# A change to a kernel

A Trainium2 kernel in raw Bass. Each change is traced through the code before it is run; then its result is given, and at the end why.

## The inputs

The reference program's inputs, by name, type and shape:

~~~text
x: float32 [128, 64, 512]
adj: bool [128, 64, 64]
L0_gnn_ln1_g: float32 [512]
L0_gnn_ln1_b: float32 [512]
L0_gnn_ln2_g: float32 [512]
L0_gnn_ln2_b: float32 [512]
L0_gnn_Wq: float32 [512, 512]
L0_gnn_bq: float32 [512]
L0_gnn_Wk: float32 [512, 512]
L0_gnn_bk: float32 [512]
L0_gnn_Wv: float32 [512, 512]
L0_gnn_bv: float32 [512]
L0_gnn_Wo: float32 [512, 512]
L0_gnn_bo: float32 [512]
L0_gnn_W1: float32 [512, 2048]
L0_gnn_b1: float32 [2048]
L0_gnn_W2: float32 [2048, 512]
L0_gnn_b2: float32 [512]
~~~

## The kernel

This version passes the check below. Parts that the changes do not touch are left out, as marked.

~~~python
from contextlib import ExitStack
import concourse.bass as bass
from concourse import mybir
F32 = mybir.dt.float32
F32R = mybir.dt.float32r
U8 = mybir.dt.uint8
ALU = mybir.AluOpType
ACT = mybir.ActivationFunctionType
AX = mybir.AxisListType
P = 128
GRAPHS, NODES, HID = 128, 64, 512
HEADS = 8
HD = HID // HEADS
FF = 4 * HID
TOKENS = GRAPHS * NODES
KC = HID // P
FC = FF // P
TILES = 4
GT = TILES * P
NG = TOKENS // GT
EPS = 1e-5
SCALE = HD ** -0.5
NEG = -1.0e9 / SCALE
UNITS = 3 * KC
ORDER = [("S", 0), ("U", 0), ("U", 1), ("S", 1), ("U", 2), ("P", 0), ("U", 3), ("S", 2), ("O", 0), ("U", 4),
         ("P", 1), ("U", 5), ("S", 3), ("W", 0), ("U", 6), ("O", 1), ("P", 2), ("U", 7), ("W", 1), ("O", 2),
         ("U", 8), ("P", 3), ("U", 9), ("W", 2), ("O", 3), ("U", 10), ("U", 11), ("W", 3)]
FIRST_UNITS = [3 * m + which for which in range(3) for m in range(KC)]
LATE_UNITS = [3 * t + 2 for t in range(TILES)]
LAST_ORDER = [("S", 0), ("L", 2), ("S", 1), ("L", 5), ("P", 0), ("S", 2), ("L", 8), ("O", 0), ("P", 1), ("S", 3),
              ("L", 11), ("O", 1), ("W", 0), ("P", 2), ("W", 1), ("O", 2), ("P", 3), ("M", 0), ("M", 1),
              ("W", 2), ("M", 2), ("M", 3), ("O", 3), ("F", 0), ("W", 3)]
LIN = 4
WCH = 8
PIECES = [(1, 0)] + [p for c in range(1, WCH) for p in ((1, c), (2, c - 1))] + [(2, WCH - 1)]
RAW = 2
BLK = 32
QUADS = P // BLK
HR = 4
LAG = 2
def kinds_of(g):
    if not isinstance(g, int):
        return "SPOWUN"
    return ("SPOW" if g >= 0 else "") + ("U" if 0 <= g + 1 < NG else "") + ("N" if 0 <= g < NG - 2 else "")
def order_of(g):
    if isinstance(g, int) and g < 0:
        return [("U", j) for j in FIRST_UNITS if g == -1] + [("T", k) for k in range(KC)]
    if is_last(g):
        return LAST_ORDER
    late = LATE_UNITS if isinstance(g, int) and g == NG - 2 else []
    return [(k, n) for k, n in ORDER if k in kinds_of(g) and not (k == "U" and n in late)]
def units_through(g, j):
    order = FIRST_UNITS if is_first(g) else list(range(UNITS))
    if is_last(g):
        order = [i for i in order if i not in LATE_UNITS] + LATE_UNITS
    return UNITS * g + order.index(j) + 1
def lin_uses(g):
    return [(g, k, n) for k, n in order_of(g) if k in "UTOWL"]
def ring_place(g, kind, n):
    if isinstance(g, int):
        uses = [u for i in range(-2, g + 1) for u in lin_uses(i)]
        at = uses.index((g, kind, n))
        return at % LIN, uses[at - LIN] if at >= LIN else None
    uses = lin_uses(g)
    at = [u[1:] for u in uses].index((kind, n))
    assert len(uses) % LIN == 0 and len(lin_uses(-2) + lin_uses(-1) + lin_uses(0)) % LIN == 0
    return at % LIN, uses[at - LIN] if at >= LIN else (g - 1, *uses[at - LIN][1:])
def bank_of(g, kind, n):
    return ring_place(g, kind, n)[0]
def wait(eng, sem, value):
    if not isinstance(value, int) or value > 0:
        eng.wait_ge(sem, value)
def is_first(g):
    return isinstance(g, int) and g == 0
def is_last(g):
    return isinstance(g, int) and g == NG - 1
def wait_apart(eng, sem, value, passed):
    wait(eng, sem, value)
    if not isinstance(value, int):
        eng.sem_inc(passed, 1)
def split3(pe, out, lhs, rhs, first, last):
    pe.matmul(out, lhs[1], rhs[0], start=first, stop=False)
    pe.matmul(out, lhs[0], rhs[1], start=False, stop=False)
    return pe.matmul(out, lhs[0], rhs[0], start=False, stop=last)
def adj_layer(nc, x_dram, adj, ln1_g, ln1_b, ln2_g, ln2_b, wq, bq, wk, bk, wv, bv, wo, bo, w1, b1, w2, b2, out_dram):
    x1_dram = nc.dram_tensor("x1_scratch", (TOKENS, HID), F32, kind="Internal").ap()
# ... lines 87 to 91 left out
    with ctx:
        def placer(stack):
            return lambda name, shape, dt=F32: stack.enter_context(nc.sbuf_tensor(name, shape, dt))
        def sem(name):
            return ctx.enter_context(nc.semaphore(name))
        sb = placer(ctx)
        ident = sb("ident", [P, P])
        minus_half = sb("minus_half", [P, TILES])
        cols = sb("cols", [P, 4, KC])
        mlp_cols = sb("mlp_cols", [P, 2, KC])
        b1_cols = sb("b1_cols", [P, FC])
# ... lines 103 to 105 left out
        rstd = sb("rstd", [P, TILES])
        row_max = sb("row_max", [P, HEADS])
        row_sum = sb("row_sum", [P, HEADS])
        row_inv = sb("row_inv", [P, HEADS])
        start = nc.sbuf_base
        with ExitStack() as phase:
            sb = placer(phase)
            wqkv_hi, wqkv_lo = ([sb(f"w{c}_{s}", [P, KC, HID], F32R) for c in "qkv"] for s in ("hi", "lo"))
            nxT_hi = sb("nxT_hi", [P, KC, GT], F32R)
            nxT_lo = sb("nxT_lo", [P, KC, GT], F32R)
            z1T = sb("z1T", [P, KC, GT])
            x = [sb(f"x{i}", [P, TILES, HID]) for i in range(2)]
            qT0 = sb("qT0", [P, KC, GT])
            kT0 = sb("kT0", [P, TILES, KC, 2, 2, NODES])
            v0 = sb("v0", [P, TILES, HID])
            early_end = nc.sbuf_base
            wo_hi, wo_lo = (sb(f"wo_{s}", [P, KC, HID], F32R) for s in ("hi", "lo"))
            xres = sb("xres", [P, 2, HID])
            bv_all = sb("bv_all", [P, HID])
            bo_all = sb("bo_all", [P, HID])
            qT = [qT0, sb("qT1", [P, KC, GT])]
            kT = [kT0, sb("kT1", [P, TILES, KC, 2, 2, NODES])]
            v = [v0, sb("v1", [P, TILES, HID])]
            softmax = sb("softmax", [P, 2, 2, HEADS, NODES])
            scores, expd = softmax[:, 0], softmax[:, 1]
            prob = sb("prob", [P, 2, HEADS, NODES])
            probT = sb("probT", [P, 2, KC, 2, 2, NODES])
            attT_hi = sb("attT_hi", [P, 2, HID], F32R)
            attT_lo = sb("attT_lo", [P, 2, HID], F32R)
            mask = sb("mask", [P, 2, TILES, NODES], U8)
            w_hi, w_lo = wqkv_hi + [wo_hi], wqkv_lo + [wo_lo]
        with ExitStack() as phase:
            sb = placer(phase)
            assert nc.sbuf_base == start
            w1_hi, w1_lo = (sb(f"w1_{s}", [P, KC, FF], F32R) for s in ("hi", "lo"))
            mlp_nxT_hi = sb("mlp_nxT_hi", [P, KC, GT], F32R)
            mlp_nxT_lo = sb("mlp_nxT_lo", [P, KC, GT], F32R)
            z2T = sb("z2T", [P, KC, GT])
            x1_0 = sb("x1_0", [P, TILES, HID])
            zn = sb("zn", [P, TILES, HID])
            raw = sb("raw", [P, RAW, KC * FF // WCH])
            hT = sb("hT", [P, 2, GT])
            assert nc.sbuf_base <= early_end
            w2_hi, w2_lo = (sb(f"w2_{s}", [P, FC, HID], F32R) for s in ("hi", "lo"))
            x1 = [x1_0, sb("x1_1", [P, TILES, HID])]
            hT_hi = sb("hT_hi", [P, HR, GT], F32R)
            hT_lo = sb("hT_lo", [P, HR, GT], F32R)
            b2_all = sb("b2_all", [P, HID])
        with ExitStack() as phase:
            lin = [phase.enter_context(nc.psum_tensor(f"lin{i}", [P, GT], F32)) for i in range(LIN)]
            ps_scores = phase.enter_context(nc.psum_tensor("ps_scores", [P, 2, HEADS, NODES], F32))
            ps_probT = phase.enter_context(nc.psum_tensor("ps_probT", [P, 2, KC, P], F32))
        with ExitStack() as phase:
            ps_out = [phase.enter_context(nc.psum_tensor(f"ps_out{i}", [P, HID], F32)) for i in range(TILES)]
            ps_t = [phase.enter_context(nc.psum_tensor(f"ps_t{i}", [P, GT], F32)) for i in range(2)]
            ps_h = [phase.enter_context(nc.psum_tensor(f"ps_h{i}", [P, GT], F32)) for i in range(2)]
        raw_w = [qT[1][:, :, :], v[1][:, :, :], softmax.rearrange("p s b h n -> p (s b) (h n)"), qT[1][:, :, :]]
        x0_loaded = [sem(f"x0_loaded{t}") for t in range(TILES)]
        x_loaded = [sem(f"x_loaded{i}") for i in range(2)]
        mask_loaded = [sem(f"mask_loaded{i}") for i in range(2)]
        xres_loaded = [sem(f"xres_loaded{i}") for i in range(2)]
        x1_stored = [sem(f"x1_stored{i}") for i in range(2)]
        w_loaded, w_hi_done, w_lo_done = ([sem(f"w{c}_{s}") for c in "qkvo"] for s in ("loaded", "hi_done", "lo_done"))
        cols_loaded, rows_loaded, mlp_cols_loaded = sem("cols_loaded"), sem("rows_loaded"), sem("mlp_cols_loaded")
        filled, ident_done = sem("filled"), sem("ident_done")
        k_zeroed, probT_zeroed = sem("k_zeroed"), sem("probT_zeroed")
        stats_done, moments_done, var_done = sem("stats_done"), sem("moments_done"), sem("var_done")
        rstd_done, zn_done, t_done = sem("rstd_done"), sem("zn_done"), sem("t_done")
        z_transposed = sem("z_transposed")
        nx_done, nx_hi_done, nx_split = sem("nx_done"), sem("nx_hi_done"), sem("nx_split")
        u_done, q_done, k_done, v_done = sem("u_done"), sem("q_done"), sem("k_done"), sem("v_done")
        s_done, neg_filled, masked, max_done = sem("s_done"), sem("neg_filled"), sem("masked"), sem("max_done")
        shifted, exp_done, sum_done, inv_done = sem("shifted"), sem("exp_done"), sem("sum_done"), sem("inv_done")
        prob_done, pt_done, probT_done = sem("prob_done"), sem("pt_done"), sem("probT_done")
        o_done, att_hi_done, att_split = sem("o_done"), sem("att_hi_done"), sem("att_split")
        mask_passed, fill_passed, stats_passed = sem("mask_passed"), sem("fill_passed"), sem("stats_passed")
        proj_done, xres_biased, x1_done = sem("proj_done"), sem("xres_biased"), sem("x1_done")
        x1_loaded = [sem(f"x1_loaded{i}") for i in range(2)]
        out_stored = [sem(f"out_stored{i}") for i in range(2)]
        raw_loaded = [sem(f"raw_loaded{i}") for i in range(RAW)]
        b2_loaded = sem("b2_loaded")
        piece_hi, piece_lo = sem("piece_hi"), sem("piece_lo")
        mlp_stats_done, mlp_moments_done, mlp_var_done = (sem(f"mlp_{s}_done") for s in ("stats", "moments", "var"))
        mlp_rstd_done, mlp_zn_done, mlp_t_done = (sem(f"mlp_{s}_done") for s in ("rstd", "zn", "t"))
        mlp_nx_done, mlp_nx_hi_done, mlp_nx_split = sem("mlp_nx_done"), sem("mlp_nx_hi_done"), sem("mlp_nx_split")
        mlp_stats_passed, zn_passed, first_t_done = sem("mlp_stats_passed"), sem("zn_passed"), sem("first_t_done")
        up_done, gelu_done, h_hi_done = sem("up_done"), sem("gelu_done"), sem("h_hi_done")
        h_split, down_done, tile_summed = sem("h_split"), sem("down_done"), sem("tile_summed")
        x1_biased, out_done = sem("x1_biased"), sem("out_done")
        def piece_views(n):
            which, c = PIECES[n]
            per, rows, source, hi, lo = ((FF // WCH, KC, w1_cols, w1_hi, w1_lo) if which == 1 else
                                         (FC // WCH, FC // WCH, w2_rows, w2_hi, w2_lo))
            cut = slice(c * per, (c + 1) * per)
            cut = (slice(None), slice(None), cut) if which == 1 else (slice(None), cut)
            return raw[:, n % RAW, :].rearrange("p (c n) -> p c n", c=rows), source[cut], hi[cut], lo[cut]
        block = ctx.enter_context(nc.Block())
        @block.sync
        def _(sp):
            def load_x(g, par):
                if isinstance(g, int) and g < 4:
                    wait(sp, t_done, KC * (g - 1))
                else:
                    sp.wait_ge(z_transposed, g - 3)
                sp.dma_start(x[par][:, :, :], x_groups[g]).then_inc(x_loaded[par], 16)
            def load_mask(g, par):
                with nc.allow_non_contiguous_dma(reason="rows of 64 flags"):
                    sp.dma_start(mask[:, par], adj_groups[g]).then_inc(mask_loaded[par], 16)
            def load_xres(g, t):
                wait(sp, x1_stored[t % 2], 16 * (2 * g + t // 2))
                sp.dma_start(xres[:, t % 2], x_tiles[g * TILES + t]).then_inc(xres_loaded[t % 2], 16)
            def store_x1(g, t):
                sp.wait_ge(x1_done, TILES * g + t + 1)
                sp.dma_start(x1_tiles[g * TILES + t], xres[:, t % 2]).then_inc(x1_stored[t % 2], 16)
            def body(g, par):
                if not isinstance(g, int) or g + 3 < NG:
                    load_x(g + 3, 1 - par)
                if "U" in kinds_of(g):
                    load_mask(g + 1, 1 - par)
                load_xres(g, 0)
                load_xres(g, 1)
                if is_last(g):
                    sp.wait_ge(proj_done, TILES * g)
                    load_x1(0, 0)
                    for n in range(RAW):
                        load_piece(n)
                store_x1(g, 0)
                load_xres(g, 2)
                store_x1(g, 1)
                load_xres(g, 3)
                if is_last(g):
                    load_piece(RAW)
                store_x1(g, 2)
                store_x1(g, 3)
            def load_piece(n):
                wait(sp, piece_lo, n - RAW + 1)
                to, source, _, _ = piece_views(n)
                sp.dma_start(to, source).then_inc(raw_loaded[n % RAW], 16)
            def load_x1(g, par):
                wait(sp, out_stored[par], 32 * (g - par) if not isinstance(g, int) else 64 * (g // 2))
                sp.dma_start(x1[par][:, :, :], x1_groups[g]).then_inc(x1_loaded[par], 16)
            def mlp_body(g, par):
                if not isinstance(g, int) or g + 1 < NG:
                    load_x1(g + 1, 1 - par)
                if is_first(g):
                    for n in range(RAW + 2, len(PIECES)):
                        load_piece(n)
                for t in range(TILES):
                    sp.wait_ge(out_done, TILES * g + t + 1)
                    sp.dma_start(out_tiles[g * TILES + t], x1[par][:, t, :]).then_inc(out_stored[par], 16)
# ... lines 256 to 282 left out
        def _(pool):
            pool.memset(ident[:, :], 0.0).then_inc(filled, 1)
            pool.memset(minus_half[:, :], -0.5).then_inc(filled, 1)
            pool.wait_ge(filled, 2)
            pool.affine_select(out=ident[:, :], in_=ident[:, :], compare_op=ALU.not_equal, fill=1.0,
                               base=0, pattern=[[-1, P]], channel_multiplier=1).then_inc(ident_done, 1)
            def rstd_of(g):
                pool.wait_ge(var_done, g + 1)
                pool.tensor_tensor(rstd[:, :], var_eps[:, :], minus_half[:, :], ALU.pow).then_inc(rstd_done, 1)
            def fill_neg(g, t):
                wait_apart(pool, exp_done, TILES * g + t - 1, fill_passed)
                pool.memset(scores[:, t % 2], NEG).then_inc(neg_filled, 1)
            def bias_xres(g, t):
                pool.wait_ge(xres_loaded[t % 2], 16 * (2 * g + t // 2 + 1))
                pool.tensor_tensor(xres[:, t % 2], xres[:, t % 2], bo_all[:, :], ALU.add).then_inc(xres_biased, 1)
            def body(g):
                fill_neg(g, 0)
                fill_neg(g, 1)
                bias_xres(g, 0)
                bias_xres(g, 1)
                fill_neg(g, 2)
                if "N" in kinds_of(g):
                    rstd_of(g + 2)
                fill_neg(g, 3)
                if is_last(g):
                    mlp_rstd(0)
                    split_lo(0)
                    split_lo(1)
                bias_xres(g, 2)
                bias_xres(g, 3)
            def mlp_rstd(g):
                pool.wait_ge(mlp_var_done, g + 1)
                pool.tensor_tensor(rstd[:, :], var_eps[:, :], minus_half[:, :], ALU.pow).then_inc(mlp_rstd_done, 1)
            def bias_x1(g, par, t):
                pool.wait_ge(mlp_zn_done, TILES * g + t + 1)
                pool.tensor_tensor(x1[par][:, t, :], x1[par][:, t, :], b2_all[:, :], ALU.add).then_inc(x1_biased, 1)
            def split_lo(n):
                pool.wait_ge(piece_hi, n + 1)
                source, _, hi, lo = piece_views(n)
                pool.tensor_tensor(lo, source, hi.bitcast(F32), ALU.subtract).then_inc(piece_lo, 1)
            def mlp_ln(g, par):
                mlp_rstd(g)
                for t in range(TILES):
                    bias_x1(g, par, t)
            def zero_kT(par):
                pool.memset(kT[par][:, :, :, :, :, :], 0.0).then_inc(k_zeroed, 1)
            def weight_lo(i, part):
                pool.wait_ge(w_hi_done[i], 1)
                pool.tensor_tensor(w_lo[i][:, part, :], raw_w[i][:, part], w_hi[i][:, part, :].bitcast(F32),
                                   ALU.subtract).then_inc(w_lo_done[i], 1)
            zero_kT(0)
            rstd_of(0)
            weight_lo(0, slice(KC // 2, KC))
            weight_lo(1, slice(0, KC))
            zero_kT(1)
            for par in range(2):
                pool.memset(probT[:, par], 0.0).then_inc(probT_zeroed, 1)
            rstd_of(1)
            pool.wait_ge(rows_loaded, 16 * 2)
            pool.wait_ge(w_lo_done[2], 1)
            body(0)
            with pool.Fori(1, NG - 4, 2) as g:
                body(g)
                body(g + 1)
            for g in range(NG - 3, NG):
                body(g)
            for m in range(FC):
                if m + LAG < len(PIECES):
                    split_lo(m + LAG)
                if m == 3:
                    mlp_rstd(1)
                if m == 7:
                    pool.wait_ge(b2_loaded, 16)
                if 7 <= m < 7 + TILES:
                    bias_x1(0, 0, m - 7)
                if 11 <= m < 11 + TILES:
                    bias_x1(1, 1, m - 11)
            with pool.Fori(1, NG - 2, 2) as g:
                mlp_ln(g + 1, 0)
                mlp_ln(g + 2, 1)
        @block.scalar
        def _(act):
            with nc.allow_non_contiguous_dma(reason="one value per channel"):
                for i, b in enumerate((ln1_g, ln1_b, bq, bk)):
                    act.dma_start(cols[:, i], b.rearrange("(c p) -> p c", p=P)).then_inc(cols_loaded, 16)
            def weight_hi(i):
                act.wait_ge(w_loaded[i], 16)
                act.activation(w_hi[i][:, :, :], raw_w[i], ACT.Copy).then_inc(w_hi_done[i], 1)
            def affine(g, k):
                source = z1T[:, k]
                if isinstance(g, int) and g < 2:
                    source = lin[bank_of(g - 2, "T", k)][:, :]
                    act.wait_ge(t_done, KC * g + k + 1)
                    wait(act, nx_split, KC * (g - 1) + k + 1)
                else:
                    act.wait_ge(z_transposed, g - 1)
                act.activation(z1T[:, k], source, ACT.Identity, scale=cols[:, 0, k:k + 1],
                               bias=cols[:, 1, k:k + 1]).then_inc(nx_done, 1)
            def nx_hi(g, k):
                act.wait_ge(nx_done, KC * g + k + 1)
                act.wait_ge(u_done, UNITS * g)
                act.activation(nxT_hi[:, k], z1T[:, k], ACT.Copy).then_inc(nx_hi_done, 1)
            def take_q(g, par, m, bank):
                act.wait_ge(u_done, units_through(g, 3 * m))
                act.activation(qT[par][:, m, :], lin[bank][:, :], ACT.Identity,
                               bias=cols[:, 2, m:m + 1]).then_inc(q_done, 1)
            def take_k(g, par, m, bank):
                act.wait_ge(u_done, units_through(g, 3 * m + 1))
                for h in range(2):
                    rows = slice(h * HD, (h + 1) * HD)
                    act.activation(kT[par][rows, :, m, :, h, :],
                                   lin[bank][rows, :].rearrange("p (t a n) -> p t a n", a=2, n=NODES), ACT.Identity,
                                   bias=cols[rows, 3, m:m + 1]).then_inc(k_done, 1)
            def exponent(g, t):
                act.wait_ge(shifted, TILES * g + t + 1)
                wait(act, prob_done, TILES * g + t - 1)
                act.activation(expd[:, t % 2], scores[:, t % 2], ACT.Exp, scale=SCALE).then_inc(exp_done, 1)
            def take_probT(g, t):
                act.wait_ge(pt_done, TILES * g + t + 1)
                wait(act, o_done, TILES * g + t - 1)
                for h in range(2):
                    for a in range(2):
                        act.activation(probT[a * NODES:(a + 1) * NODES, t % 2, :, h, a, :],
                                       ps_probT[h * NODES:(h + 1) * NODES, t % 2, :, a * NODES:(a + 1) * NODES],
                                       ACT.Copy).then_inc(probT_done, 1)
            def att_hi(g, t):
                act.wait_ge(o_done, TILES * g + t + 1)
                wait(act, proj_done, TILES * g + t - 1)
                act.activation(attT_hi[:, t % 2], lin[bank_of(g, "O", t)][:, :], ACT.Copy)\
                   .then_inc(att_hi_done, 1)
            def body(g, par):
                def unit(j):
                    if "U" in kinds_of(g):
                        take = take_q if j % 3 == 0 else take_k
                        take(g + 1, 1 - par, j // 3, bank_of(g, "U", j))
                unit(0)
                exponent(g, 0)
                unit(1)
                exponent(g, 1)
                take_probT(g, 0)
                unit(3)
                exponent(g, 2)
                att_hi(g, 0)
                unit(4)
                take_probT(g, 1)
                exponent(g, 3)
                unit(6)
                att_hi(g, 1)
                take_probT(g, 2)
                unit(7)
                att_hi(g, 2)
                take_probT(g, 3)
                unit(9)
                att_hi(g, 3)
                unit(10)
                if "N" in kinds_of(g):
                    for k in range(KC):
                        affine(g + 2, k)
                    for k in range(KC):
                        nx_hi(g + 2, k)
# ... lines 443 to 461 left out
            def split_hi(n):
                act.wait_ge(raw_loaded[n % RAW], 16 * (n // RAW + 1))
                source, _, hi, _ = piece_views(n)
                act.activation(hi, source, ACT.Copy).then_inc(piece_hi, 1)
            def mlp_affine(g, k):
                if is_first(g):
                    act.wait_ge(first_t_done, k + 1)
                else:
                    act.wait_ge(mlp_t_done, g)
                act.activation(z2T[:, k], ps_t[k % 2][:, :] if is_first(g) else z2T[:, k], ACT.Identity,
                               scale=mlp_cols[:, 0, k:k + 1],
                               bias=mlp_cols[:, 1, k:k + 1]).then_inc(mlp_nx_done, 1)
            def mlp_body(g):
                for m in range(FC):
                    n = FC * g + m
                    act.wait_ge(up_done, n + 1)
                    wait(act, h_split, n - 1)
                    act.activation(hT[:, m % 2], ps_h[m % 2][:, :], ACT.Gelu,
                                   bias=b1_cols[:, m:m + 1]).then_inc(gelu_done, 1)
                    if is_first(g) and m == 0:
                        act.wait_ge(proj_done, TILES * NG)
                        act.wait_ge(x1_done, TILES * NG)
                    act.wait_ge(gelu_done, n + 1)
                    wait(act, down_done, n - HR + 1)
                    act.activation(hT_hi[:, m % HR], hT[:, m % 2], ACT.Copy).then_inc(h_hi_done, 1)
                    if is_first(g) and m + LAG < len(PIECES):
# ... lines 488 to 496 left out
            for k in range(KC):
                affine(0, k)
            weight_hi(1)
            act.dma_start(bv_all[:, :], bv.partition_broadcast(P)).then_inc(rows_loaded, 16)
            act.dma_start(bo_all[:, :], bo.partition_broadcast(P)).then_inc(rows_loaded, 16)
            with nc.allow_non_contiguous_dma(reason="one value per channel"):
                for to, b in ((mlp_cols[:, 0], ln2_g), (mlp_cols[:, 1], ln2_b), (b1_cols[:, :], b1)):
                    act.dma_start(to, b.rearrange("(c p) -> p c", p=P)).then_inc(mlp_cols_loaded, 16)
            weight_hi(2)
            for m in range(KC):
                take_q(0, 0, m, bank_of(-1, "U", 3 * m))
            weight_hi(3)
            act.wait_ge(k_zeroed, 1)
            for m in range(KC):
                take_k(0, 0, m, bank_of(-1, "U", 3 * m + 1))
            for k in range(KC):
                affine(1, k)
                nx_hi(1, k)
            for i in range(4):
                act.wait_ge(w_lo_done[i], 2 if i == 0 else 1)
            act.wait_ge(k_zeroed, 2)
            body(0, 0)
            with act.Fori(1, NG - 4, 2) as g:
                body(g, 1)
                body(g + 1, 0)
            for g in range(NG - 3, NG - 1):
                body(g, g % 2)
            last_body(NG - 1)
            mlp_body(0)
            with act.Fori(1, NG - 2, 2) as g:
                mlp_body(g)
                mlp_body(g + 1)
            mlp_body(NG - 1)
        @block.vector
        def _(dve):
            def weight_lo(i, part):
                dve.wait_ge(w_hi_done[i], 1)
                dve.tensor_tensor(w_lo[i][:, part, :], raw_w[i][:, part], w_hi[i][:, part, :].bitcast(F32),
                                  ALU.subtract).then_inc(w_lo_done[i], 1)
            def ln_stats(g, par, t):
                if is_first(g):
                    dve.wait_ge(x0_loaded[t], 16)
                elif t == 0:
                    dve.wait_ge(x_loaded[par], 8 * (g + par))
                dve.bn_stats(stats[:, t, :], x[par][:, t, :]).then_inc(stats_done, 1)
            def ln_var(g):
                wait_apart(dve, stats_done, TILES * (g + 1), stats_passed)
                for t in range(TILES):
                    dve.bn_aggr(moments[:, t, :], stats[:, t, :]).then_inc(moments_done, 1)
                dve.wait_ge(moments_done, TILES * (g + 1))
                dve.tensor_scalar(var_eps[:, :], moments[:, :, 1], EPS, None, ALU.add).then_inc(var_done, 1)
            def ln_norm(g, par, t):
                dve.wait_ge(rstd_done, g + 1)
                dve.tensor_scalar(x[par][:, t, :], x[par][:, t, :], moments[:, t, 0:1], rstd[:, t:t + 1],
                                  ALU.subtract, ALU.mult).then_inc(zn_done, 1)
            def blocks_transposed(to, source, i, j):
                tokens, channels = (slice(q * BLK, (q + 1) * BLK) for q in (i, j))
                return dve.transpose(to[channels, :, :].rearrange("p k (t n) -> p t k n", n=P)[:, :, :, tokens],
                                     source[tokens, :, :].rearrange("p t (k n) -> p t k n", n=P)[:, :, :, channels])
            def ln_transpose(g, par, first, last):
                for n in range(first, last):
                    if n == 0:
                        dve.wait_ge(nx_split, KC * g)
                        wait_apart(dve, zn_done, TILES * (g + 1), zn_passed)
                    ins = blocks_transposed(z1T, x[par], n // QUADS, n % QUADS)
                    if n == QUADS * QUADS - 1:
                        ins.then_inc(z_transposed, 1)
            def nx_lo(g, k):
                if is_first(g):
                    dve.wait_ge(nx_done, KC * g + k + 1)
                    dve.tensor_copy(nxT_hi[:, k], z1T[:, k]).then_inc(nx_hi_done, 1)
                dve.wait_ge(nx_hi_done, KC * g + k + 1)
                dve.tensor_tensor(nxT_lo[:, k], z1T[:, k], nxT_hi[:, k].bitcast(F32),
                                  ALU.subtract).then_inc(nx_split, 1)
            def take_v(g, par, t, bank):
                dve.wait_ge(u_done, units_through(g, 3 * t + 2))
                dve.tensor_tensor(v[par][:, t, :], lin[bank][:, :], bv_all[:, :], ALU.add).then_inc(v_done, 1)
            def mask_and_shift(g, par, t):
                n = TILES * g + t
                if t == 0:
                    dve.wait_ge(mask_loaded[par], 8 * (g - par) + 16)
                dve.wait_ge(neg_filled, n + 1)
                wait_apart(dve, s_done, n + 1, mask_passed)
                flags = mask[:, par, t, :].unsqueeze(1).broadcast_to((P, HEADS, NODES))
                dve.copy_predicated(scores[:, t % 2], flags, ps_scores[:, t % 2]).then_inc(masked, 1)
                dve.wait_ge(masked, n + 1)
                dve.tensor_reduce(row_max[:, :], scores[:, t % 2], AX.X, ALU.max).then_inc(max_done, 1)
                dve.wait_ge(max_done, n + 1)
                dve.tensor_tensor(scores[:, t % 2], scores[:, t % 2],
                                  row_max[:, :].unsqueeze(2).broadcast_to((P, HEADS, NODES)),
                                  ALU.subtract).then_inc(shifted, 1)
            def normalise(g, t):
                n = TILES * g + t
                dve.wait_ge(exp_done, n + 1)
                dve.tensor_reduce(row_sum[:, :], expd[:, t % 2], AX.X, ALU.add).then_inc(sum_done, 1)
                dve.wait_ge(sum_done, n + 1)
                dve.reciprocal(row_inv[:, :], row_sum[:, :]).then_inc(inv_done, 1)
                dve.wait_ge(inv_done, n + 1)
                wait(dve, pt_done, n - 1)
                dve.tensor_tensor(prob[:, t % 2], expd[:, t % 2],
                                  row_inv[:, :].unsqueeze(2).broadcast_to((P, HEADS, NODES)),
                                  ALU.mult).then_inc(prob_done, 1)
            def att_lo(g, t):
                bank = bank_of(g, "O", t)
                n = TILES * g + t
                dve.wait_ge(att_hi_done, n + 1)
                dve.tensor_tensor(attT_lo[:, t % 2], lin[bank][:, :], attT_hi[:, t % 2].bitcast(F32),
                                  ALU.subtract).then_inc(att_split, 1)
            def residual(g, t):
                bank = bank_of(g, "W", t)
                n = TILES * g + t
                dve.wait_ge(proj_done, n + 1)
                dve.wait_ge(xres_biased, n + 1)
                dve.tensor_tensor(xres[:, t % 2], lin[bank][:, :], xres[:, t % 2], ALU.add).then_inc(x1_done, 1)
            def body(g, par):
                def unit_v(t):
                    if ("U", 3 * t + 2) in order_of(g):
                        take_v(g + 1, 1 - par, t, bank_of(g, "U", 3 * t + 2))
                ln = "N" in kinds_of(g)
                mask_and_shift(g, par, 0)
                if ln:
                    ln_stats(g + 2, par, 0)
                    ln_stats(g + 2, par, 1)
                normalise(g, 0)
                mask_and_shift(g, par, 1)
                unit_v(0)
                if ln:
                    ln_stats(g + 2, par, 2)
                    ln_stats(g + 2, par, 3)
                    ln_var(g + 2)
                normalise(g, 1)
                mask_and_shift(g, par, 2)
                att_lo(g, 0)
                if ln:
                    ln_norm(g + 2, par, 0)
                    ln_norm(g + 2, par, 1)
                unit_v(1)
                normalise(g, 2)
                mask_and_shift(g, par, 3)
                residual(g, 0)
                if ln:
                    ln_norm(g + 2, par, 2)
                    ln_norm(g + 2, par, 3)
                att_lo(g, 1)
                normalise(g, 3)
                if ln:
                    ln_transpose(g + 2, par, 0, 4)
                residual(g, 1)
                att_lo(g, 2)
                if ln:
                    ln_transpose(g + 2, par, 4, 5)
                unit_v(2)
                if ln:
                    ln_transpose(g + 2, par, 5, 12)
                residual(g, 2)
                att_lo(g, 3)
                if ln:
                    ln_transpose(g + 2, par, 12, 16)
                unit_v(3)
                if ln:
                    for k in range(KC):
                        nx_lo(g + 2, k)
                residual(g, 3)
            def last_body(g, par):
                def late_v(t):
                    take_v(g, par, t, bank_of(g, "L", 3 * t + 2))
# ... lines 663 to 693 left out
            def mlp_ln_stats(g, par, t):
                if t == 0:
                    dve.wait_ge(x1_loaded[par], 8 * (g - par) + 16)
                dve.bn_stats(stats[:, t, :], x1[par][:, t, :]).then_inc(mlp_stats_done, 1)
            def mlp_ln_var(g):
                wait_apart(dve, mlp_stats_done, TILES * (g + 1), mlp_stats_passed)
                for t in range(TILES):
                    dve.bn_aggr(moments[:, t, :], stats[:, t, :]).then_inc(mlp_moments_done, 1)
                dve.wait_ge(mlp_moments_done, TILES * (g + 1))
                dve.tensor_scalar(var_eps[:, :], moments[:, :, 1], EPS, None, ALU.add).then_inc(mlp_var_done, 1)
            def mlp_ln_norm(g, par, t):
                dve.wait_ge(mlp_rstd_done, g + 1)
                if isinstance(g, int) and g == 1:
                    dve.wait_ge(first_t_done, KC)
                else:
                    wait(dve, mlp_t_done, g - 1)
                dve.tensor_scalar(zn[:, t, :], x1[par][:, t, :], moments[:, t, 0:1], rstd[:, t:t + 1],
                                  ALU.subtract, ALU.mult).then_inc(mlp_zn_done, 1)
            def mlp_transpose(g, n):
                if n == 0:
                    wait(dve, mlp_nx_split, KC * g)
                    wait_apart(dve, mlp_zn_done, TILES * (g + 1), zn_passed)
                ins = blocks_transposed(z2T, zn, n // QUADS, n % QUADS)
                if n == QUADS * QUADS - 1:
                    ins.then_inc(mlp_t_done, 1)
            def mlp_split_nx(g, k):
                dve.wait_ge(mlp_nx_done, KC * g + k + 1)
                wait(dve, up_done, FC * g)
                dve.tensor_copy(mlp_nxT_hi[:, k], z2T[:, k]).then_inc(mlp_nx_hi_done, 1)
                dve.wait_ge(mlp_nx_hi_done, KC * g + k + 1)
                dve.tensor_tensor(mlp_nxT_lo[:, k], z2T[:, k], mlp_nxT_hi[:, k].bitcast(F32),
                                  ALU.subtract).then_inc(mlp_nx_split, 1)
            def mlp_body(g, par):
# ... lines 727 to 745 left out
                for t in range(TILES):
                    if t < TILES - 1:
                        dve.wait_ge(tile_summed, (TILES - 1) * g + t + 1)
                    else:
                        dve.wait_ge(down_done, FC * (g + 1))
                    dve.wait_ge(x1_biased, TILES * g + t + 1)
                    dve.tensor_tensor(x1[par][:, t, :], ps_out[t][:, :], x1[par][:, t, :], ALU.add)\
                       .then_inc(out_done, 1)
            for g in range(2):
# ... lines 755 to 759 left out
                if g == 0:
                    weight_lo(0, slice(0, KC // 2))
                    for k in range(KC):
                        nx_lo(0, k)
                    weight_lo(2, slice(0, KC))
            weight_lo(3, slice(0, KC))
            dve.wait_ge(rows_loaded, 16 * 2)
            for t in range(TILES):
                take_v(0, 0, t, bank_of(-1, "U", 3 * t + 2))
            for k in range(KC):
                nx_lo(1, k)
            dve.wait_ge(w_lo_done[1], 1)
            dve.wait_ge(probT_zeroed, 2)
            body(0, 0)
            with dve.Fori(1, NG - 4, 2) as g:
                body(g, 1)
                body(g + 1, 0)
            for g in range(NG - 3, NG - 1):
                body(g, g % 2)
            last_body(NG - 1, 1)
            mlp_body(0, 0)
            with dve.Fori(1, NG - 2, 2) as g:
                mlp_body(g, 1)
                mlp_body(g + 1, 0)
            mlp_body(NG - 1, 1)
        @block.tensor
        def _(pe):
            def take_bank(g, kind, n):
                bank, last = ring_place(g, kind, n)
                if last is not None:
                    i, kind, n = last
                    which = {"U": (q_done, k_done, v_done)[n % 3], "L": v_done, "T": nx_done, "O": att_split,
                             "W": x1_done}[kind]
                    if kind == "L":
                        pe.wait_ge(v_done, KC * i + n // 3 + 1)
                    elif kind == "U":
                        per = 2 if n % 3 == 1 else 1
                        pe.wait_ge(which, per * (KC * (i + 1) + n // 3 + 1))
                    elif kind == "T":
                        pe.wait_ge(which, KC * (i + 2) + n + 1)
                    else:
                        pe.wait_ge(which, TILES * i + n + 1)
                return lin[bank]
            def transposes(g, par, k, bank):
                pe.wait_ge(zn_done, TILES * (g + 1))
                for t in range(TILES):
                    mm = pe.transpose(bank[:, t * P:(t + 1) * P], x[par][:, t, k * P:(k + 1) * P], ident[:, :])
                mm.then_inc(t_done, 1)
            def unit(g, j, bank):
                m, which = j // 3, j % 3
                if is_first(g) and m == 0:
                    pe.wait_ge(w_lo_done[which], 2 if which == 0 else 1)
                for c in range(KC):
                    if j == 0:
                        pe.wait_ge(nx_split, KC * g + c + 1)
                    nx = (nxT_hi[:, c, :], nxT_lo[:, c, :])
                    if which < 2:
                        lhs = tuple(w[which][:, c, m * P:(m + 1) * P] for w in (w_hi, w_lo))
                        rhs = nx
                    else:
                        lhs = tuple(n[:, m * P:(m + 1) * P] for n in nx)
                        rhs = tuple(w[2][:, c, :] for w in (w_hi, w_lo))
                    mm = split3(pe, bank[:, :], lhs, rhs, c == 0, c == KC - 1)
                mm.then_inc(u_done, 1)
            def score(g, par, t):
                n = TILES * g + t
                if t == 0:
                    pe.wait_ge(q_done, KC * (g + 1))
                    pe.wait_ge(k_done, 2 * KC * (g + 1))
                wait(pe, masked, n - 1)
                for m in range(KC):
                    for a in range(2):
                        mm = pe.matmul(ps_scores[a * NODES:(a + 1) * NODES, t % 2, 2 * m:2 * m + 2, :],
                                       qT[par][:, m, t * P + a * NODES:t * P + (a + 1) * NODES],
                                       kT[par][:, t, m, a, :, :], start=True, stop=True)
                mm.then_inc(s_done, 1)
            def prob_transposes(g, t):
                n = TILES * g + t
                pe.wait_ge(prob_done, n + 1)
                wait(pe, probT_done, 4 * (n - 1))
                for m in range(KC):
                    mm = pe.transpose(ps_probT[:, t % 2, m, :], prob[:, t % 2, 2 * m:2 * m + 2, :], ident[:, :])
                mm.then_inc(pt_done, 1)
            def attend(g, par, t, bank):
                pe.wait_ge(probT_done, 4 * (TILES * g + t + 1))
                if is_last(g):
                    pe.wait_ge(v_done, TILES * g + t + 1)
                elif t == 0:
                    pe.wait_ge(v_done, TILES * (g + 1))
                for h in range(HEADS):
                    rows = slice((h % 2) * HD, (h % 2 + 1) * HD)
                    mm = pe.matmul(bank[rows, (h // 2) * P:(h // 2 + 1) * P], v[par][:, t, h * HD:(h + 1) * HD],
                                   probT[:, t % 2, h // 2, h % 2, :, :], start=True, stop=True)
                mm.then_inc(o_done, 1)
            def project(g, t, bank):
                if is_first(g) and t == 0:
                    pe.wait_ge(w_lo_done[3], 1)
                pe.wait_ge(att_split, TILES * g + t + 1)
                for c in range(KC):
                    mm = split3(pe, bank[:, :], tuple(a[:, t % 2, c * P:(c + 1) * P] for a in (attT_hi, attT_lo)),
                                tuple(w[3][:, c, :] for w in (w_hi, w_lo)), c == 0, c == KC - 1)
                mm.then_inc(proj_done, 1)
            def body(g, par):
                for kind, n in order_of(g):
                    if kind == "S":
                        score(g, par, n)
                    elif kind == "P":
                        prob_transposes(g, n)
                    elif kind == "M":
                        first_transposes(n)
                    elif kind == "F":
                        pe.wait_ge(probT_done, 4 * (TILES * NG - 1))
                        up(0, 0)
                    elif kind == "L":
                        unit(g, n, take_bank(g, "L", n))
                    elif kind == "U":
                        unit(g + 1, n, take_bank(g, "U", n))
                    elif kind == "O":
                        attend(g, par, n, take_bank(g, "O", n))
                    elif kind == "W":
                        project(g, n, take_bank(g, "W", n))
                    else:
                        transposes(g + 2, par, n, take_bank(g, "T", n))
            def first_transposes(k):
                if k == 0:
                    pe.wait_ge(mlp_zn_done, TILES)
                    pe.wait_ge(masked, TILES * NG)
                wait(pe, mlp_nx_done, k - 1)
                for t in range(TILES):
                    mm = pe.transpose(ps_t[k % 2][:, t * P:(t + 1) * P], zn[:, t, k * P:(k + 1) * P], ident[:, :])
                mm.then_inc(first_t_done, 1)
            def up(g, m):
                n = FC * g + m
                wait(pe, gelu_done, n - 1)
                if is_first(g) and m % 2 == 0:
                    pe.wait_ge(piece_lo, PIECES.index((1, m // 2)) + 1)
                for c in range(KC):
                    if m == 0:
                        pe.wait_ge(mlp_nx_split, KC * g + c + 1)
                    mm = split3(pe, ps_h[m % 2][:, :], tuple(w[:, c, m * P:(m + 1) * P] for w in (w1_hi, w1_lo)),
                                (mlp_nxT_hi[:, c, :], mlp_nxT_lo[:, c, :]), c == 0, c == KC - 1)
                mm.then_inc(up_done, 1)
            def down(g, m):
                pe.wait_ge(h_split, FC * g + m + 1)
                if m == 0:
                    wait(pe, out_done, TILES * g)
                if m == 0 and is_first(g):
                    pe.wait_ge(x1_done, TILES * NG)
                if is_first(g) and m % 2 == 0:
                    pe.wait_ge(piece_lo, PIECES.index((2, m // 2)) + 1)
                for t in range(TILES):
                    mm = split3(pe, ps_out[t][:, :], tuple(h[:, m % HR, t * P:(t + 1) * P] for h in (hT_hi, hT_lo)),
                                (w2_hi[:, m, :], w2_lo[:, m, :]), m == 0, m == FC - 1)
                    if m == FC - 1 and t < TILES - 1:
                        mm.then_inc(tile_summed, 1)
                mm.then_inc(down_done, 1)
            def mlp_body(g):
                for m in range(FC):
                    if not (is_first(g) and m == 0):
                        up(g, m)
                    if m >= LAG:
                        down(g, m - LAG)
                for m in range(FC - LAG, FC):
                    down(g, m)
            pe.wait_ge(ident_done, 1)
            for t in range(TILES):
                pe.wait_ge(zn_done, t + 1)
                for k in range(KC):
                    mm = pe.transpose(lin[bank_of(-2, "T", k)][:, t * P:(t + 1) * P], x[0][:, t, k * P:(k + 1) * P],
                                      ident[:, :])
                    if t == TILES - 1:
                        mm.then_inc(t_done, 1)
            body(-1, 1)
            body(0, 0)
# ... lines 934 to 944 left out
_INS = ["x", "adj"] + [f"L0_gnn_{n}" for n in ("ln1_g", "ln1_b", "ln2_g", "ln2_b", "Wq", "bq", "Wk", "bk", "Wv", "bv",
                                               "Wo", "bo", "W1", "b1", "W2", "b2")]
def kernel(**inputs):
# ... lines 948 to 952 left out
    for name in _INS:
# ... lines 954 to 957 left out
        args.append(nc.dram_tensor(f"in_{name}", a.shape, mybir.dt.from_np(a.dtype), kind="ExternalInput").ap())
    out = nc.dram_tensor("out", (TOKENS, HID), F32, kind="ExternalOutput").ap()
# ... lines 960 to 963 left out
~~~

## The check

Each version is built for the chip and then run in the instruction-level simulator with its race detector on. The run must end, and the outputs must be finite and agree with the reference within bounds. A version can fail by a data race, a semaphore race, a deadlock, NaN or inf, wrong values, a read of memory that it has not written, or a refusal by the build. The simulator fills memory that was never written with NaN and refuses most reads of bytes that still belong to an earlier tile.

## Change 1, to the kernel above

~~~diff
--- before.py
+++ after.py
@@ -116,20 +116,21 @@
             z1T = sb("z1T", [P, KC, GT])
             x = [sb(f"x{i}", [P, TILES, HID]) for i in range(2)]
             qT0 = sb("qT0", [P, KC, GT])
-            kT0 = sb("kT0", [P, TILES, KC, 2, 2, NODES])
+            kT0 = sb("kT0", [P, KC, GT])
             v0 = sb("v0", [P, TILES, HID])
+            sb("spare", [P, KC, GT])
             early_end = nc.sbuf_base
             wo_hi, wo_lo = (sb(f"wo_{s}", [P, KC, HID], F32R) for s in ("hi", "lo"))
             xres = sb("xres", [P, 2, HID])
             bv_all = sb("bv_all", [P, HID])
             bo_all = sb("bo_all", [P, HID])
             qT = [qT0, sb("qT1", [P, KC, GT])]
-            kT = [kT0, sb("kT1", [P, TILES, KC, 2, 2, NODES])]
+            kT = [kT0, sb("kT1", [P, KC, GT])]
             v = [v0, sb("v1", [P, TILES, HID])]
             softmax = sb("softmax", [P, 2, 2, HEADS, NODES])
             scores, expd = softmax[:, 0], softmax[:, 1]
             prob = sb("prob", [P, 2, HEADS, NODES])
-            probT = sb("probT", [P, 2, KC, 2, 2, NODES])
+            probT = sb("probT", [P, 2, KC, 2, NODES])
             attT_hi = sb("attT_hi", [P, 2, HID], F32R)
             attT_lo = sb("attT_lo", [P, 2, HID], F32R)
             mask = sb("mask", [P, 2, TILES, NODES], U8)
@@ -168,7 +169,6 @@
         w_loaded, w_hi_done, w_lo_done = ([sem(f"w{c}_{s}") for c in "qkvo"] for s in ("loaded", "hi_done", "lo_done"))
         cols_loaded, rows_loaded, mlp_cols_loaded = sem("cols_loaded"), sem("rows_loaded"), sem("mlp_cols_loaded")
         filled, ident_done = sem("filled"), sem("ident_done")
-        k_zeroed, probT_zeroed = sem("k_zeroed"), sem("probT_zeroed")
         stats_done, moments_done, var_done = sem("stats_done"), sem("moments_done"), sem("var_done")
         rstd_done, zn_done, t_done = sem("rstd_done"), sem("zn_done"), sem("t_done")
         z_transposed = sem("z_transposed")
@@ -324,19 +324,13 @@
                 mlp_rstd(g)
                 for t in range(TILES):
                     bias_x1(g, par, t)
-            def zero_kT(par):
-                pool.memset(kT[par][:, :, :, :, :, :], 0.0).then_inc(k_zeroed, 1)
             def weight_lo(i, part):
                 pool.wait_ge(w_hi_done[i], 1)
                 pool.tensor_tensor(w_lo[i][:, part, :], raw_w[i][:, part], w_hi[i][:, part, :].bitcast(F32),
                                    ALU.subtract).then_inc(w_lo_done[i], 1)
-            zero_kT(0)
             rstd_of(0)
             weight_lo(0, slice(KC // 2, KC))
             weight_lo(1, slice(0, KC))
-            zero_kT(1)
-            for par in range(2):
-                pool.memset(probT[:, par], 0.0).then_inc(probT_zeroed, 1)
             rstd_of(1)
             pool.wait_ge(rows_loaded, 16 * 2)
             pool.wait_ge(w_lo_done[2], 1)
@@ -388,11 +382,8 @@
                                bias=cols[:, 2, m:m + 1]).then_inc(q_done, 1)
             def take_k(g, par, m, bank):
                 act.wait_ge(u_done, units_through(g, 3 * m + 1))
-                for h in range(2):
-                    rows = slice(h * HD, (h + 1) * HD)
-                    act.activation(kT[par][rows, :, m, :, h, :],
-                                   lin[bank][rows, :].rearrange("p (t a n) -> p t a n", a=2, n=NODES), ACT.Identity,
-                                   bias=cols[rows, 3, m:m + 1]).then_inc(k_done, 1)
+                act.activation(kT[par][:, m, :], lin[bank][:, :], ACT.Identity,
+                               bias=cols[:, 3, m:m + 1]).then_inc(k_done, 1)
             def exponent(g, t):
                 act.wait_ge(shifted, TILES * g + t + 1)
                 wait(act, prob_done, TILES * g + t - 1)
@@ -402,7 +393,7 @@
                 wait(act, o_done, TILES * g + t - 1)
                 for h in range(2):
                     for a in range(2):
-                        act.activation(probT[a * NODES:(a + 1) * NODES, t % 2, :, h, a, :],
+                        act.activation(probT[a * NODES:(a + 1) * NODES, t % 2, :, h, :],
                                        ps_probT[h * NODES:(h + 1) * NODES, t % 2, :, a * NODES:(a + 1) * NODES],
                                        ACT.Copy).then_inc(probT_done, 1)
             def att_hi(g, t):
@@ -506,7 +497,6 @@
             for m in range(KC):
                 take_q(0, 0, m, bank_of(-1, "U", 3 * m))
             weight_hi(3)
-            act.wait_ge(k_zeroed, 1)
             for m in range(KC):
                 take_k(0, 0, m, bank_of(-1, "U", 3 * m + 1))
             for k in range(KC):
@@ -514,7 +504,6 @@
                 nx_hi(1, k)
             for i in range(4):
                 act.wait_ge(w_lo_done[i], 2 if i == 0 else 1)
-            act.wait_ge(k_zeroed, 2)
             body(0, 0)
             with act.Fori(1, NG - 4, 2) as g:
                 body(g, 1)
@@ -769,7 +758,6 @@
             for k in range(KC):
                 nx_lo(1, k)
             dve.wait_ge(w_lo_done[1], 1)
-            dve.wait_ge(probT_zeroed, 2)
             body(0, 0)
             with dve.Fori(1, NG - 4, 2) as g:
                 body(g, 1)
@@ -793,8 +781,7 @@
                     if kind == "L":
                         pe.wait_ge(v_done, KC * i + n // 3 + 1)
                     elif kind == "U":
-                        per = 2 if n % 3 == 1 else 1
-                        pe.wait_ge(which, per * (KC * (i + 1) + n // 3 + 1))
+                        pe.wait_ge(which, KC * (i + 1) + n // 3 + 1)
                     elif kind == "T":
                         pe.wait_ge(which, KC * (i + 2) + n + 1)
                     else:
@@ -825,13 +812,15 @@
                 n = TILES * g + t
                 if t == 0:
                     pe.wait_ge(q_done, KC * (g + 1))
-                    pe.wait_ge(k_done, 2 * KC * (g + 1))
+                    pe.wait_ge(k_done, KC * (g + 1))
                 wait(pe, masked, n - 1)
-                for m in range(KC):
-                    for a in range(2):
-                        mm = pe.matmul(ps_scores[a * NODES:(a + 1) * NODES, t % 2, 2 * m:2 * m + 2, :],
-                                       qT[par][:, m, t * P + a * NODES:t * P + (a + 1) * NODES],
-                                       kT[par][:, t, m, a, :, :], start=True, stop=True)
+                for h in range(2):
+                    rows = slice(h * HD, (h + 1) * HD)
+                    for m in range(KC):
+                        for a in range(2):
+                            nodes = slice(t * P + a * NODES, t * P + (a + 1) * NODES)
+                            mm = pe.matmul(ps_scores[a * NODES:(a + 1) * NODES, t % 2, 2 * m + h, :],
+                                           qT[par][rows, m, nodes], kT[par][rows, m, nodes], start=True, stop=True)
                 mm.then_inc(s_done, 1)
             def prob_transposes(g, t):
                 n = TILES * g + t
@@ -846,10 +835,13 @@
                     pe.wait_ge(v_done, TILES * g + t + 1)
                 elif t == 0:
                     pe.wait_ge(v_done, TILES * (g + 1))
-                for h in range(HEADS):
-                    rows = slice((h % 2) * HD, (h % 2 + 1) * HD)
-                    mm = pe.matmul(bank[rows, (h // 2) * P:(h // 2 + 1) * P], v[par][:, t, h * HD:(h + 1) * HD],
-                                   probT[:, t % 2, h // 2, h % 2, :, :], start=True, stop=True)
+                for a in range(2):
+                    keys = slice(a * NODES, (a + 1) * NODES)
+                    for h in range(HEADS):
+                        rows = slice((h % 2) * HD, (h % 2 + 1) * HD)
+                        out = (h // 2) * P + a * NODES
+                        mm = pe.matmul(bank[rows, out:out + NODES], v[par][keys, t, h * HD:(h + 1) * HD],
+                                       probT[keys, t % 2, h // 2, h % 2, :], start=True, stop=True)
                 mm.then_inc(o_done, 1)
             def project(g, t, bank):
                 if is_first(g) and t == 0:
~~~

### Trace

1. The hunks in order.
- `kT0`, `kT1` become `[P, KC, GT]`; `spare` `[P, KC, GT]` is added; `probT` becomes `[P, 2, KC, 2, NODES]`.
- `k_zeroed` and `probT_zeroed` are removed.
- Pool: `zero_kT` and the `probT` memsets are removed.
- `take_k`: one activation over 128 partitions, one `k_done` increment.
- `take_probT`: the `a` index leaves the destination.
- Act loses two `k_zeroed` waits, DVE the `probT_zeroed` wait.
- `take_bank`, `score`: `k_done` thresholds lose the factor 2.
- `score`: 16 matmuls with K=64, M=64, N=64 into `ps_scores[:, t % 2]`.
- `attend`: 16 matmuls with K=64, M=64, N=64 into one `lin` bank.

2. SBUF layout. Old `kT0` held 4·4·2·2·64 = 4096 floats, 16 KiB. New `kT0` is 2048 floats, 8 KiB, and `spare` adds 8 KiB. `early_end` is unchanged, so `assert nc.sbuf_base <= early_end` holds. Offsets in KiB from `start`: wqkv 0–48, nxT 48–64, `z1T` 64–72, `x` 72–88, `qT0` 88–96, `kT0` 96–104, `v0` 104–112 (was 112–120), `spare` 112–120. The early MLP tensors run from 0 to `hT`: 64+16+8+8+8+8+4 = 116. `x1_0`, `zn` and `raw` lie over the parity-0 buffers `qT0`, `kT0` and `v0`, and the last group, 15, uses parity 1. `v0` now lies under `raw` (104–112), first loaded after `sp.wait_ge(proj_done, TILES * g)` = 60, which follows group 14's last `attend` through `o_done`, `att_hi_done` and `att_split`. That move is closed.

3. Late region, offsets from `early_end`: `wo` 0–16, `xres` 16–20, `bv_all` 20–22, `bo_all` 22–24, `qT1` 24–32, `kT1` 32–40, `v1` 40–48 (was 48–56), `softmax` 48–56, `prob` 56–60, `probT` 60–64, `attT` 64–72, `mask` 72–72.5. MLP, from the end of `hT` at -4: `w2_hi` -4 to 28, `w2_lo` 28 to 60, `x1_1` 60 to 68, `hT_hi` 68 to 76. `x1_1` now overlays `probT` and `attT_hi` instead of the second half of `softmax` and `prob`. Its load is issued in SP's `mlp_body(0)`, after `store_x1(15, 3)` waited `x1_done` ≥ 64, which follows `proj_done` 64. `hT_hi` waits `proj_done` and `x1_done` at 64. The first `w2` piece is `PIECES[2]`; Pool's `split_lo(2)` waits `piece_hi` ≥ 3, and where Act issues `split_hi(2)` is in lines left out, so that is not decided here.

4. Unwritten bytes once the memsets go. `take_k` writes `kT[par][:, m, :]` whole for m = 0..3, all 2048 floats. `take_probT` writes partitions `a*64..` × m × h × 64 for h, a in {0,1}, all of `probT[:, t % 2]`. No padding remains to be read. `spare` is never read. The transpose gives `ps_probT` partitions (h, key) and columns (a, query); the copy with 64-partition offset keeps its earlier form.

5. Counts on `k_done`. It is now 1 per `take_k`, 4 per group. `score(0, 0)` waits 4, `score(15, 0)` waits 64, and 16 groups give 64. In `take_bank`, a last use `(-1, "U", 1)` needs 4·0+0+1 = 1, and `(7, "U", 10)` needs 4·8+3+1 = 36, the `take_k(8, m=3)`. These agree with the `q_done` form.

6. Waits that left with the memsets. `k_zeroed` ordered Pool's memsets before Act's `kT` writes, and `probT_zeroed` ordered them before the softmax chain. Did they also carry another order? `probT_zeroed` ≥ 2 told DVE that Pool's `weight_lo(1)` was issued earlier; DVE still has `dve.wait_ge(w_lo_done[1], 1)`, and Act still waits all four `w_lo_done`. The `raw_w` aliases `qT[1]`, `v[1]`, `softmax` stay covered by those lines and by `pool.wait_ge(w_lo_done[2], 1)`. Nothing is lost.

7. Values. In `score`, lhsT `qT[par][rows, m, nodes]` and rhs `kT[par][rows, m, nodes]` both start at partition `h*64`; the result is head `2m+h`, graph `a`. In `attend`, `v[par][keys, t, head]` against `probT[keys, ..., h//2, h%2, :]` gives channels × queries at column `(h//2)*128 + a*64`, the layout `project` reads. Operands are fp32 SBUF at partitions 0 or 64, outputs fp32 PSUM at 0 or 64. Each matmul has `start=True, stop=True` on its own columns, so cleared bits harm nothing. The arithmetic is right.

8. Banks in `score`. `ps_scores[:, t % 2]` is 8·64·4 = 2048 bytes, one bank. For g=0, t=0 the issue order is:
- 1–8: h=0, row tile 0, alternating output partitions 0–63 and 64–127, heads 0, 2, 4, 6.
- 9: h=1, m=0, a=0, row tile 64, partitions 0–63, head 1.
- 10: h=1, m=0, a=1, row tile 64, partitions 64–127.

Matmul 7 (row tile 0, partitions 0–63) and matmul 9 (row tile 64, partitions 0–63) write the same bank and quadrants, at different columns. Matmuls 8 and 10 do the same on 64–127. Before the change K was 128, a single row tile.

9. Does anything order 7 before 9? The only waits are `q_done`, `k_done` and `masked`, all ahead of the loop, and the only increment is on matmul 16. The Trainium skill, TensorE: Matmul & The Clock Gate, states that matmuls start and end in program order, and also that matmuls on different row groups run concurrently, starting about 4 ns apart. Program order therefore does not make 7 finish before 9 starts. The Trainium skill, PSUM — Partial Sum Buffer, states that different row tiles may not access one bank at the same time, that software has to synchronise them, and that two such writes of one tiling mode into one bank × quadrant raise the collision error. Putting `h` outermost cuts the crossings to one per call but leaves that one unguarded. This is a bank conflict with no semaphore, on the first `("S", 0)` of group 0.

10. `attend`. `lin[bank]` is 512 floats, one bank. With a=0 matmuls 1–8 use row tile 0, with a=1 matmuls 9–16 use row tile 64. Matmul 7 (h=6, partitions 0–63, column 384) and matmul 9 (h=0, partitions 0–63, column 64) share bank and quadrants, with no wait between them. It is the same fault, met later at `("O", 0)`.

11. Across calls, `score(g, t+1)` writes the other bank, and `wait(pe, masked, n - 1)` guards reuse against DVE. `("O", 0)` is followed by a unit in another `lin` bank through `take_bank`. These add no conflict.

12. Weighing. Space, counts, coverage and values close in steps 2 to 7, apart from the unseen placement of `split_hi(2)`, which could matter only in the last group. The unguarded change of row tile within one bank is present in every `score` and `attend` call on every schedule, and is met first in `score(0, 0, 0)`. The forecast is a PSUM bank conflict reported as a race; a refusal at build for the same pair, or a detector that accepts PE queue order, are the lesser possibilities.

Verdict before the run: it fails with a data race (chance of passing: 30 in 100).

### Result

The version failed with a data race.

~~~text
PsumBankConflict: PSUM bank conflict (core 0): PE WRITE(ps_scores) and the earlier PE WRITE(ps_scores) both use PSUM bank 4, partitions 0-31, and nothing orders them: the earlier instruction is PE instruction #183 and engine PE is only synchronized with PE instructions through #160. PSUM collision: two Tensor Engine matmuls from different row tiles (stationary operands at SBUF partitions 0 and 64, tiling mode 64x64) write the same PSUM bank quadrant (partitions 0-63 and 0-63) without ordering. The PE array runs different row tiles of one tiling mode concurrently; on trn2 this is NRT error 1004 (PSUM_COLLISION) at 4 or more fp32 columns per matmul and silently wrong sums at 1-2 columns.
Prior Instruction I-3472 :  PE Matmult out=[dt.float32@ps_scores_set+384:[[1024, 64], [1, 64]]] in=[dt.float32@kT0_set+1536:[[2048, 64], [1, 64]], dt.float32@qT0_set+1536:[[2048, 64], [1, 64]]] start_tensor_calc=True stop_tensor_calc=True tile_size=(64, 64) tile_position=(0, 0) 
Current Instruction I-3474 :  PE Matmult out=[dt.float32@ps_scores_set+64:[[1024, 64], [1, 64]]] in=[dt.float32@kT0_set+131072:[[2048, 64], [1, 64]], dt.float32@qT0_set+131072:[[2048, 64], [1, 64]]] start_tensor_calc=True stop_tensor_calc=True tile_size=(64, 64) tile_position=(64, 0) 
~~~

## Trying a fix

Steps 8 and 9 found it: I-3472 (`ps_scores` offset 384, head 6) and I-3474 (offset 64, head 1) are matmuls 7 and 9. Step 10's pair in `attend` needs the same cure. A repair must make PE await the first row tile's completion before using the second.

~~~diff
--- before.py
+++ after.py
@@ -179,4 +179,5 @@
         prob_done, pt_done, probT_done = sem("prob_done"), sem("pt_done"), sem("probT_done")
         o_done, att_hi_done, att_split = sem("o_done"), sem("att_hi_done"), sem("att_split")
+        half_scored, half_attended = sem("half_scored"), sem("half_attended")
         mask_passed, fill_passed, stats_passed = sem("mask_passed"), sem("fill_passed"), sem("stats_passed")
         proj_done, xres_biased, x1_done = sem("proj_done"), sem("xres_biased"), sem("x1_done")
@@ -822,4 +823,7 @@
                             mm = pe.matmul(ps_scores[a * NODES:(a + 1) * NODES, t % 2, 2 * m + h, :],
                                            qT[par][rows, m, nodes], kT[par][rows, m, nodes], start=True, stop=True)
+                    if h == 0:
+                        mm.then_inc(half_scored, 1)
+                        pe.wait_ge(half_scored, n + 1)
                 mm.then_inc(s_done, 1)
             def prob_transposes(g, t):
@@ -843,4 +847,7 @@
                         mm = pe.matmul(bank[rows, out:out + NODES], v[par][keys, t, h * HD:(h + 1) * HD],
                                        probT[keys, t % 2, h // 2, h % 2, :], start=True, stop=True)
+                    if a == 0:
+                        mm.then_inc(half_attended, 1)
+                        pe.wait_ge(half_attended, TILES * g + t + 1)
                 mm.then_inc(o_done, 1)
             def project(g, t, bank):
~~~

Each call increments its semaphore once, on the eighth matmul, and waits for `TILES * g + t + 1` before the ninth, so the row tiles never overlap in a bank; later increments follow the wait on PE. Two semaphores replace the two that were removed. The remaining risks are register pressure from the extra waits in the `Fori` body and a later fault that the stop at group 0 hid. A pass is likely. Chance of passing: 86 in 100.

The patched version passed the check.

The run confirms the two waits together, for the simulator; the patched version was not run on a chip. They cure the fault: row tile 64 starts only once row tile 0's last matmul has finished. The layout without padding and the 64-partition contraction stay; what is given up is the overlap of the two row tiles within a call. The `attend` wait was not tested alone, and no further printed place needs the mend. A wait is not the only possible repair, as the text before the patch has it: separate banks for the two row tiles' outputs would also do, though `lin`, `ps_scores` and `ps_probT` already fill all eight banks here.

## Why change 1 failed

The deciding rule is in the message and in the Trainium skill, PSUM — Partial Sum Buffer: two row tiles of one tiling mode may not write one bank and quadrant without synchronisation, and disjoint columns do not help. Before the change, `score` and `attend` contracted over all 128 partitions of the zero-padded `kT` and `probT`, so each call used a single row tile. With 64 columns per matmul a chip would raise error 1004.

The trace in hindsight. Steps 8 and 9 decided the case, and both hold. The first result settles two doubts of step 12: the build accepted the pair, and the detector does not take PE queue order across row tiles. Step 10's conflict in `attend` was never reported, since the failing run stopped earlier and the patched version guards it. Step 3 left `split_hi(2)` open because its place is in left-out lines; the patched version ran to the end with the same layout, so the check found no fault there.

To carry over. When a change cuts a matmul's contraction below 128 partitions so that operands start in different row tiles, here at 0 and at 64, list bank and quadrant of each output. Matmuls from different row tiles of one tiling mode whose outputs share a bank and quadrant need to be ordered by a wait or an explicit drain, unless they are moved apart, for example to separate banks, or kept on a single row tile; disjoint columns and PE program order do not suffice.
